# Layer-1 attention: extra tensor-engine matmuls that fill the steps between the last score products and the first expert tiles

A Trainium2 kernel in raw Bass, reviewed for correctness before it was run.

## The reference

~~~python
import numpy as np
import jax
import jax.numpy as jnp
def _softmax(x, axis=-1):
    return jax.nn.softmax(x, axis=axis)
def _gelu(x):
    return jax.nn.gelu(x, approximate=True)
def _silu(x):
    return jax.nn.silu(x)
def _sigmoid(x):
    return jax.nn.sigmoid(x)
def _layernorm(x, axis=-1, eps=1e-05):
    m = jnp.mean(x, axis=axis, keepdims=True)
    v = jnp.var(x, axis=axis, keepdims=True)
    return (x - m) / jnp.sqrt(v + eps)
def _scatter_add(tgt, idx, src, axis=0):
    return tgt.at[idx].add(src)
def _segment_sum(src, seg, n):
    return jax.ops.segment_sum(src, seg, n)
kernel_name = 'mk_seq_postln_d2_jaxref_r8_027044'
def setup_inputs(seed: int=0):
    np.random.seed(seed)
    _w = jnp.asarray
    def _L0_attn_setup():
        import jax, jax.numpy as jnp
        import numpy as np
        FEATURE_DIM = 16
        NUM_HEADS = 16
        HEAD_DIM = 64
        R2 = float(np.sqrt(2.0))
        RD = float(np.sqrt(FEATURE_DIM))
        RRD = float(np.sqrt(RD))
        RMS_EPS = 1e-05
        def taylor_exp(x):
            x2 = (x[..., :, None] * x[..., None, :]).reshape(*x.shape[:-1], FEATURE_DIM * FEATURE_DIM) / R2
            ones = jnp.ones_like(x[..., :1])
            return jnp.concatenate([ones, x / RRD, x2 / RD], axis=-1)
        def _reference_tuple_inner(hidden_states, Wq, Wk, Wv, Wo, g_weight):
            b, l, _ = hidden_states.shape
            q = (hidden_states @ Wq.T).reshape(b, l, NUM_HEADS, FEATURE_DIM).transpose(0, 2, 1, 3)
            k = (hidden_states @ Wk.T).reshape(b, l, NUM_HEADS, FEATURE_DIM).transpose(0, 2, 1, 3)
            v = (hidden_states @ Wv.T).reshape(b, l, NUM_HEADS, HEAD_DIM).transpose(0, 2, 1, 3)
            qf = taylor_exp(q)
            kf = taylor_exp(k)
            A_qk = jnp.einsum('bhnd,bhmd->bhnm', qf, kf)
            A_qk = jnp.tril(A_qk)
            y = jnp.einsum('bhnm,bhme->bhne', A_qk, v)
            kv_state = jnp.einsum('bhnd,bhnf->bhfd', kf, v)[:, :, None]
            rms = jax.lax.rsqrt(jnp.mean(y * y, axis=-1, keepdims=True) + RMS_EPS)
            y = y * rms * g_weight
            y = y.transpose(0, 2, 1, 3).reshape(b, l, NUM_HEADS * HEAD_DIM)
            out = y @ Wo.T
            return (out, kv_state)
        key = jax.random.key(seed)
        ks = jax.random.split(key, 5)
        b, l, d_model = (4, 256, 128)
        inp = {'hidden_states': jax.random.normal(ks[0], (b, l, d_model), dtype=jnp.float32), 'Wq': jax.random.normal(ks[1], (FEATURE_DIM * NUM_HEADS, d_model), dtype=jnp.float32) * 0.02, 'Wk': jax.random.normal(ks[2], (FEATURE_DIM * NUM_HEADS, d_model), dtype=jnp.float32) * 0.02, 'Wv': jax.random.normal(ks[3], (NUM_HEADS * HEAD_DIM, d_model), dtype=jnp.float32) * 0.02, 'Wo': jax.random.normal(ks[4], (d_model, NUM_HEADS * HEAD_DIM), dtype=jnp.float32) * 0.02, 'g_weight': jnp.ones((HEAD_DIM,), dtype=jnp.float32)}
        return inp
    _L0_attn_in = _L0_attn_setup()
    def _L0_ffn_setup():
        import jax, jax.numpy as jnp
        import numpy as np
        D_MODEL = 128
        HIDDEN = 512
        N_ROUTING = 2
        key = jax.random.key(seed)
        ks = jax.random.split(key, 10)
        s = 0.02
        x = jax.random.normal(ks[0], (4, 512, D_MODEL), dtype=jnp.float32)
        gate_w = jax.random.normal(ks[1], (N_ROUTING, D_MODEL), dtype=jnp.float32) * s
        w1 = jax.random.normal(ks[2], (N_ROUTING, D_MODEL, HIDDEN), dtype=jnp.float32) * s
        b1 = jax.random.normal(ks[3], (N_ROUTING, HIDDEN), dtype=jnp.float32) * s
        w2 = jax.random.normal(ks[4], (N_ROUTING, HIDDEN, D_MODEL), dtype=jnp.float32) * s
        b2 = jax.random.normal(ks[5], (N_ROUTING, D_MODEL), dtype=jnp.float32) * s
        sw1 = jax.random.normal(ks[6], (D_MODEL, HIDDEN), dtype=jnp.float32) * s
        sb1 = jax.random.normal(ks[7], (HIDDEN,), dtype=jnp.float32) * s
        sw2 = jax.random.normal(ks[8], (HIDDEN, D_MODEL), dtype=jnp.float32) * s
        sb2 = jax.random.normal(ks[9], (D_MODEL,), dtype=jnp.float32) * s
        return {'x': x, 'gate_w': gate_w, 'w1': w1, 'b1': b1, 'w2': w2, 'b2': b2, 'sw1': sw1, 'sb1': sb1, 'sw2': sw2, 'sb2': sb2}
    _L0_ffn_in = _L0_ffn_setup()
    def _L1_attn_setup():
        import math
        import jax, jax.numpy as jnp
        import numpy as np
        D = 128
        NH = 16
        DH = D // NH
        def _rope(q, k, base=10000.0):
            half = q.shape[-1] // 2
            freqs = jnp.arange(half, dtype=q.dtype) / half
            theta = 1.0 / base ** freqs
            t = jnp.arange(q.shape[-2], dtype=q.dtype)
            ang = t[:, None] * theta[None, :]
            cos = jnp.cos(ang)[None, None, :, :]
            sin = jnp.sin(ang)[None, None, :, :]
            def rot(x):
                x1, x2 = (x[..., :half], x[..., half:])
                return jnp.concatenate([x1 * cos - x2 * sin, x1 * sin + x2 * cos], axis=-1)
            return (rot(q), rot(k))
        key = jax.random.key(seed)
        k1, k2, k3 = jax.random.split(key, 3)
        x = jax.random.normal(k1, (2, 256, D), dtype=jnp.float32)
        s = 1.0 / math.sqrt(D)
        W_qkv = jax.random.normal(k2, (D, 3 * D), dtype=jnp.float32) * s
        W_o = jax.random.normal(k3, (D, D), dtype=jnp.float32) * s
        return {'x': x, 'W_qkv': W_qkv, 'W_o': W_o}
    _L1_attn_in = _L1_attn_setup()
    def _L1_ffn_setup():
        import jax, jax.numpy as jnp
        import numpy as np
        B, S, D, F, E, K = (2, 256, 128, 256, 8, 2)
        key = jax.random.key(seed)
        ks = jax.random.split(key, 5)
        scale = 0.02
        return {'x': jax.random.normal(ks[0], (B, S, D), dtype=jnp.float32), 'Wg': jax.random.normal(ks[1], (E, D), dtype=jnp.float32) * scale, 'W1': jax.random.normal(ks[2], (E, F, D), dtype=jnp.float32) * scale, 'W2': jax.random.normal(ks[3], (E, F, D), dtype=jnp.float32) * scale, 'W3': jax.random.normal(ks[4], (E, D, F), dtype=jnp.float32) * scale}
    _L1_ffn_in = _L1_ffn_setup()
    _d = {'L0_attn_hidden_states': _L0_attn_in['hidden_states'], 'L0_attn_Wq': _L0_attn_in['Wq'], 'L0_attn_Wk': _L0_attn_in['Wk'], 'L0_attn_Wv': _L0_attn_in['Wv'], 'L0_attn_Wo': _L0_attn_in['Wo'], 'L0_attn_g_weight': _L0_attn_in['g_weight'], 'L0_ffn_gate_w': _L0_ffn_in['gate_w'], 'L0_ffn_w1': _L0_ffn_in['w1'], 'L0_ffn_b1': _L0_ffn_in['b1'], 'L0_ffn_w2': _L0_ffn_in['w2'], 'L0_ffn_b2': _L0_ffn_in['b2'], 'L0_ffn_sw1': _L0_ffn_in['sw1'], 'L0_ffn_sb1': _L0_ffn_in['sb1'], 'L0_ffn_sw2': _L0_ffn_in['sw2'], 'L0_ffn_sb2': _L0_ffn_in['sb2'], 'L1_attn_W_qkv': _L1_attn_in['W_qkv'], 'L1_attn_W_o': _L1_attn_in['W_o'], 'L1_ffn_Wg': _L1_ffn_in['Wg'], 'L1_ffn_W1': _L1_ffn_in['W1'], 'L1_ffn_W2': _L1_ffn_in['W2'], 'L1_ffn_W3': _L1_ffn_in['W3']}
    _x0 = _d['L0_attn_hidden_states']
    _d['L0_attn_hidden_states'] = jax.random.normal(jax.random.fold_in(jax.random.key(seed), 1), (8, 256, 128), dtype=_x0.dtype)
    del _x0
    return _d
def reference(L0_attn_hidden_states, L0_attn_Wq, L0_attn_Wk, L0_attn_Wv, L0_attn_Wo, L0_attn_g_weight, L0_ffn_gate_w, L0_ffn_w1, L0_ffn_b1, L0_ffn_w2, L0_ffn_b2, L0_ffn_sw1, L0_ffn_sb1, L0_ffn_sw2, L0_ffn_sb2, L1_attn_W_qkv, L1_attn_W_o, L1_ffn_Wg, L1_ffn_W1, L1_ffn_W2, L1_ffn_W3):
    def _L0_attn_ref(hidden_states, Wq, Wk, Wv, Wo, g_weight):
        import jax, jax.numpy as jnp
        import numpy as np
        FEATURE_DIM = 16
        NUM_HEADS = 16
        HEAD_DIM = 64
        R2 = float(np.sqrt(2.0))
        RD = float(np.sqrt(FEATURE_DIM))
        RRD = float(np.sqrt(RD))
        RMS_EPS = 1e-05
        def taylor_exp(x):
            x2 = (x[..., :, None] * x[..., None, :]).reshape(*x.shape[:-1], FEATURE_DIM * FEATURE_DIM) / R2
            ones = jnp.ones_like(x[..., :1])
            return jnp.concatenate([ones, x / RRD, x2 / RD], axis=-1)
        def _reference_tuple_inner(hidden_states, Wq, Wk, Wv, Wo, g_weight):
            b, l, _ = hidden_states.shape
            q = (hidden_states @ Wq.T).reshape(b, l, NUM_HEADS, FEATURE_DIM).transpose(0, 2, 1, 3)
            k = (hidden_states @ Wk.T).reshape(b, l, NUM_HEADS, FEATURE_DIM).transpose(0, 2, 1, 3)
            v = (hidden_states @ Wv.T).reshape(b, l, NUM_HEADS, HEAD_DIM).transpose(0, 2, 1, 3)
            qf = taylor_exp(q)
            kf = taylor_exp(k)
            A_qk = jnp.einsum('bhnd,bhmd->bhnm', qf, kf)
            A_qk = jnp.tril(A_qk)
            y = jnp.einsum('bhnm,bhme->bhne', A_qk, v)
            kv_state = jnp.einsum('bhnd,bhnf->bhfd', kf, v)[:, :, None]
            rms = jax.lax.rsqrt(jnp.mean(y * y, axis=-1, keepdims=True) + RMS_EPS)
            y = y * rms * g_weight
            y = y.transpose(0, 2, 1, 3).reshape(b, l, NUM_HEADS * HEAD_DIM)
            out = y @ Wo.T
            return (out, kv_state)
        return _reference_tuple_inner(hidden_states, Wq, Wk, Wv, Wo, g_weight)[0]
    def _L0_ffn_ref(x, gate_w, w1, b1, w2, b2, sw1, sb1, sw2, sb2):
        import jax, jax.numpy as jnp
        import numpy as np
        D_MODEL = 128
        HIDDEN = 512
        N_ROUTING = 2
        B, S, D = x.shape
        xf = x.reshape(-1, D)
        gate_scores = xf @ gate_w.T
        gate_probs = jax.nn.softmax(gate_scores, axis=-1)
        top1 = jnp.argmax(gate_probs, axis=-1)
        one_hot = jax.nn.one_hot(top1, N_ROUTING, dtype=xf.dtype)
        masked = xf[None, :, :] * one_hot.T[:, :, None]
        h = jax.nn.relu(jnp.einsum('end,edh->enh', masked, w1) + b1[:, None, :])
        expert_out = jnp.einsum('enh,ehd->end', h, w2) + b2[:, None, :]
        routing_output = expert_out.sum(axis=0)
        shared = jax.nn.relu(xf @ sw1 + sb1) @ sw2 + sb2
        return (routing_output + shared).reshape(B, S, D)
    def _L1_attn_ref(x, W_qkv, W_o):
        import math
        import jax, jax.numpy as jnp
        import numpy as np
        D = 128
        NH = 16
        DH = D // NH
        def _rope(q, k, base=10000.0):
            half = q.shape[-1] // 2
            freqs = jnp.arange(half, dtype=q.dtype) / half
            theta = 1.0 / base ** freqs
            t = jnp.arange(q.shape[-2], dtype=q.dtype)
            ang = t[:, None] * theta[None, :]
            cos = jnp.cos(ang)[None, None, :, :]
            sin = jnp.sin(ang)[None, None, :, :]
            def rot(x):
                x1, x2 = (x[..., :half], x[..., half:])
                return jnp.concatenate([x1 * cos - x2 * sin, x1 * sin + x2 * cos], axis=-1)
            return (rot(q), rot(k))
        B, T, d = x.shape
        qkv = x @ W_qkv
        q, k, v = jnp.split(qkv, 3, axis=-1)
        q = q.reshape(B, T, NH, DH).transpose(0, 2, 1, 3)
        k = k.reshape(B, T, NH, DH).transpose(0, 2, 1, 3)
        v = v.reshape(B, T, NH, DH).transpose(0, 2, 1, 3)
        q, k = _rope(q, k)
        att = jnp.einsum('bhtd,bhsd->bhts', q, k) / math.sqrt(DH)
        mask = jnp.triu(jnp.full((T, T), -jnp.inf, dtype=att.dtype), 1)
        att = att + mask
        w = jax.nn.softmax(att, axis=-1)
        y = jnp.einsum('bhts,bhsd->bhtd', w, v)
        y = y.transpose(0, 2, 1, 3).reshape(B, T, d)
        return y @ W_o
    def _L1_ffn_ref(x, Wg, W1, W2, W3):
        import jax, jax.numpy as jnp
        import numpy as np
        B, S, D, F, E, K = (2, 256, 128, 256, 8, 2)
        k = K
        scores = jnp.einsum('bsd,ed->bse', x, Wg)
        topk_scores, topk_idx = jax.lax.top_k(scores, k)
        topk_probs = jax.nn.softmax(topk_scores, axis=-1)
        h1 = jnp.einsum('bsd,efd->bsef', x, W1)
        h2 = jnp.einsum('bsd,efd->bsef', x, W2)
        hidden = jax.nn.silu(h1) * h2
        expert_out = jnp.einsum('bsef,edf->bsed', hidden, W3)
        onehot = jax.nn.one_hot(topk_idx, scores.shape[-1], dtype=x.dtype)
        gating = jnp.einsum('bsk,bske->bse', topk_probs, onehot)
        return jnp.einsum('bse,bsed->bsd', gating, expert_out)
    x = L0_attn_hidden_states
    x = _layernorm(x + _L0_attn_ref(x, L0_attn_Wq, L0_attn_Wk, L0_attn_Wv, L0_attn_Wo, L0_attn_g_weight), axis=-1)
    x = _layernorm(x + _L0_ffn_ref(x, L0_ffn_gate_w, L0_ffn_w1, L0_ffn_b1, L0_ffn_w2, L0_ffn_b2, L0_ffn_sw1, L0_ffn_sb1, L0_ffn_sw2, L0_ffn_sb2), axis=-1)
    x = _layernorm(x + _L1_attn_ref(x, L1_attn_W_qkv, L1_attn_W_o), axis=-1)
    x = _layernorm(x + _L1_ffn_ref(x, L1_ffn_Wg, L1_ffn_W1, L1_ffn_W2, L1_ffn_W3), axis=-1)
    return x
_drawn_inputs = setup_inputs
def setup_inputs(seed=0):
    import zlib
    import numpy as np
    out = dict(_drawn_inputs(seed))
    spreads = {'L0_attn_g_weight': (1.0, 0.2)}
    factors = {'L0_ffn_b1': 6.127,
     'L0_ffn_sb1': 8.0,
     'L1_ffn_Wg': 8.0,
     'L1_ffn_W1': 8.0,
     'L1_ffn_W2': 8.0,
     'L1_ffn_W3': 8.0}
    for name, (base, spread) in spreads.items():
        noise = np.random.default_rng([zlib.crc32(name.encode()), seed]).standard_normal(out[name].shape)
        drawn = base * np.exp(spread * noise) if base else spread * noise
        out[name] = jnp.asarray(drawn.astype(out[name].dtype))
    for name, factor in factors.items():
        out[name] = (out[name] * factor).astype(out[name].dtype)
    return out
~~~

## The kernel before

This version passed the check below.

Parts that the change does not touch are left out, as marked.

~~~python
from contextlib import ExitStack
import numpy as np
import concourse.bass as bass
from concourse import mybir
F32 = mybir.dt.float32
F32R = mybir.dt.float32r
BF16 = mybir.dt.bfloat16
U32 = mybir.dt.uint32
ACT = mybir.ActivationFunctionType
ALU = mybir.AluOpType
AX = mybir.AxisListType
P = 128
D = 128
NB, L = 8, 256
N = NB * L
NT = N // P
LN_EPS = 1e-5
H0, FD, E0 = 16, 16, 64
NPAIR = H0 // 2
RMS_EPS = 1e-5
SW = 384
HID, NE0 = 512, 3
HC = HID // P
# ... lines 24 to 26 left out
BT = 512
NBLK = N // BT
TB = BT // P
ROW = D + 2
ROWS = NE1 * N + 4 * P
LISTED = (4, 6, 7)
LIST_TILES = (13, 8, 18)
LIST_FROM = (0, 13, 21)
TILES = sum(LIST_TILES)
LONGEST = max(LIST_TILES)
EXPERT_LOADS = [k for first, n in zip(LIST_FROM, LIST_TILES) for k in range(first, first + n, 4)]
RING = 8
Y_RING = 16
GROUPS = ((0, 1), (2, 3), (4,), (5,), (6,), (7,))
GROUP_OF = {b: n for n, batches in enumerate(GROUPS) for b in batches}
# ... lines 42 to 47 left out
def attention0(nc, mem, dr):
    X, RES, in_f0 = mem["X"], mem["RES"], mem["in_f0"]
    ctx = ExitStack()
    with ctx:
        sb = lambda n, s, d=F32: ctx.enter_context(nc.sbuf_tensor(n, s, d))
        sem = lambda n: mem["scope"].enter_context(nc.semaphore(n))
# ... lines 54 to 76 left out
        V = sb("a0_V", [P, 2, 2, H0 * E0])
        UA = sb("a0_UA", [P, 4, 2, SW])
        Y = sb("a0_Y", [P, 2, NPAIR, L])
        Y2 = sb("a0_Y2", [P, 2, NPAIR, L])
        YN = sb("a0_YN", [P, NPAIR, L])
# ... lines 82 to 91 left out
        S = [ctx.enter_context(nc.psum_tensor(f"a0_S{i}", [P, 2, 512], F32)) for i in range(2)]
        YP = ctx.enter_context(nc.psum_tensor("a0_YP", [P, 512], F32))
        PJ = [ctx.enter_context(nc.psum_tensor(f"a0_PJ{i}", [P, 512], F32)) for i in range(2)]
        MI = ctx.enter_context(nc.psum_tensor("a0_MI", [P, 512], F32))
# ... lines 96 to 120 left out
        QUADS = NPAIR // 2
        LASTB = NB - 1
# ... lines 123 to 198 left out
        def _(act):
# ... lines 200 to 215 left out
            def copy_y(m):
                b, p = divmod(m, QUADS)
                act.wait_ge(y_ready, m + 1)
                act.activation(Y[:, b % 2, 2 * p:2 * p + 2, :].rearrange("p j n -> p (j n)"), YP[:, :], ACT.Copy)
                if b >= 2 and p == 0:
                    act.wait_ge(sum_ready, b - 1)
                act.activation(Y2[:, b % 2, 2 * p:2 * p + 2, :].rearrange("p j n -> p (j n)"), YP[:, :], ACT.Square).then_inc(y2_ready, 1)
            def root(b):
                act.wait_ge(sum_read, b + 1)
# ... lines 225 to 345 left out
        def _(pe):
# ... lines 347 to 393 left out
            def attend(m):
# ... lines 395 to 399 left out
                for j in (2 * p, 2 * p + 1):
                    pe.wait_ge(a_ready, b * NPAIR + j + 1)
                    at = j % 2 * L
                    for t in range(2):
                        for par in range(2):
                            h = 2 * j + par
                            cols = slice(0, L) if t == 0 else slice(L, SW)
                            i = pe.matmul(YP[64 * par:64 * par + 64, at + t * P:at + L], V[:, b % 2, t, h * E0:(h + 1) * E0],
                                          UA[:, j % 4, par, cols], start=(t == 0), stop=(t == 1), skip_group_check=True)
                i.then_inc(y_ready, 1)
            def sums(b):
# ... lines 411 to 417 left out
                for k in range(NPAIR):
                    q = 32 * (k % 4)
                    i = pe.matmul(sum_bank(b)[q:q + 32, 0:L], sum_sel[:, k, :], Y2[:, b % 2, k, :],
                                  start=(k < 4), stop=(k >= 4), skip_group_check=True)
                i.then_inc(sum_ready, 1)
            def spread(b, g):
# ... lines 424 to 438 left out
                for k in range(2):
                    i = pe.matmul(spread_bank(b, g)[:, k * L:(k + 1) * L], exp_sel[:, 2 * g + k, :], rr_parts[:, :],
                                  start=(k == 0), stop=True, skip_group_check=True)
                i.then_inc(spread_ready, 1)
            def output(b, t):
# ... lines 444 to 569 left out
def feed_forward0(nc, mem, dr):
    X = mem["X"]
    NC = NE0 * HC
    ctx = ExitStack()
    with ctx:
        sb = lambda n, s, d=F32: ctx.enter_context(nc.sbuf_tensor(n, s, d))
        sem = lambda n: mem["scope"].enter_context(nc.semaphore("f0_" + n))
# ... lines 577 to 593 left out
        T = [ctx.enter_context(nc.psum_tensor(f"f0_T{i}", [P, 512], F32)) for i in range(2)]
        G = ctx.enter_context(nc.psum_tensor("f0_G", [P, 512], F32))
        HP = [ctx.enter_context(nc.psum_tensor(f"f0_H{i}", [P, 512], F32)) for i in range(3)]
        O = [ctx.enter_context(nc.psum_tensor(f"f0_O{i}", [P, 512], F32)) for i in range(2)]
# ... lines 598 to 791 left out
BUFS = 4
# ... lines 793 to 894 left out
def route_onehot(dve, mem, n):
    r, tt = mem["route"], group_tiles(n)
    T = tt.stop - tt.start
# ... lines 898 to 902 left out
def route_chosen(dve, mem, n):
    r, tt = mem["route"], group_tiles(n)
    T = tt.stop - tt.start
# ... lines 906 to 913 left out
def route_rank(pe, mem, n, bank):
    r, tt = mem["route"], group_tiles(n)
    T = tt.stop - tt.start
# ... lines 917 to 920 left out
    at = 32
    i = pe.matmul(bank[:, at:at + T * NE1], r["before_b"][:, :], sel[:, tt, :].rearrange("p t e -> p (t e)"), start=True, stop=False, skip_group_check=True)
    for t in range(T - 1):
        rest, col = T - 1 - t, at + (t + 1) * NE1
        i = pe.matmul(bank[:, col:col + rest * NE1].rearrange("p (t e) -> p t e", e=NE1), r["ones_b"][:, :],
                      sel[:, tt.start + t, None, :].to_broadcast([P, rest, NE1]), start=False, stop=(n == 0 and t == T - 2), skip_group_check=True)
    if n >= 1:
        i = pe.matmul(bank[:, at:at + T * NE1].rearrange("p (t e) -> p t e", e=NE1), r["ones_b"][:, :],
                      cum[:, n, None, :].to_broadcast([P, T, NE1]), start=False, stop=True, skip_group_check=True)
    if GROUPS[n][-1] in LISTED:
        i = pe.matmul(bank[:, 96:96 + NE1], r["ones_b"][:, :], cum[:, n + 1, :], start=False, stop=True, skip_group_check=True)
    i.then_inc(mem["rk_ready"], 1)
def route_exp(pool, mem, n):
# ... lines 934 to 944 left out
def route_held(dve, mem, n):
    r, tt = mem["route"], group_tiles(n)
    T = tt.stop - tt.start
# ... lines 948 to 952 left out
def route_place(dve, mem, n):
    r, tt = mem["route"], group_tiles(n)
    T = tt.stop - tt.start
# ... lines 956 to 1119 left out
def attention1(nc, mem, dr):
    X = mem["X"]
    NH = NB * H1
    AHEAD = 23
    ctx = ExitStack()
    with ctx:
        sb = lambda n, s, d=F32: ctx.enter_context(nc.sbuf_tensor("a1_" + n, s, d))
        sem = lambda n: mem["scope"].enter_context(nc.semaphore("a1_" + n))
# ... lines 1128 to 1137 left out
        PT = mem["f1_w"][:, 0:8 * SW].rearrange("p (h n) -> p h n", n=SW)
# ... lines 1139 to 1155 left out
                                   ("sel", [P, NT, NE1], BF16), ("cum", [P, len(GROUPS) + 1, NE1], BF16),
                                   ("half", [P, NE1], F32), ("dlt", [P, NT], F32), ("ex", [P, NT], F32), ("e_base", [P, NT], F32),
                                   ("den", [P, NT], F32), ("pos", [P, NT, 2], U32), ("posf", [P, 8], F32),
                                   ("warm", [P, 1], F32), ("n_mean", [P, 2], F32), ("n_bias", [P, 2], F32),
                                   ("count", [1, 3, NE1], F32), ("tiles", [1, 3, NE1], F32),
                                   ("left", [1, NE1], F32), ("part", [1, NE1, NE1], F32), ("ends", [1, NE1], F32),
                                   ("hop", [1, NE1], F32), ("reach", [1, NE1], F32), ("expert", [1, LONGEST], F32),
                                   ("start", [1, LONGEST], F32), ("room", [1, NE1], F32),
                                   ("taken", [1, NE1 + 1], F32), ("ahead", [1, LONGEST], F32),
                                   ("tile_w", [1, TILES], U32), ("tile_row", [1, TILES], U32)):
            r[name] = sb("r_" + name, shape, dtype)
        r["top"] = mem["f1_w"][:, 8 * SW + 6 * ROW:8 * SW + 6 * ROW + 8 * NT].rearrange("p (t e) -> p t e", e=8)
        old_b = mem["b2"][:, :, :].rearrange("p e d -> p (e d)")
        at = 0
        for name, n in (("sc", NT), ("oh", 8), ("prod", 8), ("rb", 4)):
            r[name] = old_b[:, at:at + n * NE1].rearrange("p (n e) -> p n e", e=NE1)
            at += n * NE1
        mem["aim"] = sb("aim", [P, Y_RING], U32)
        mem["rxT"] = mem["w2"][:, 10:12, :].rearrange("p b d -> p (b d)")
        old_v = V1[:, 0:2, :, :, :].rearrange("p a t h c -> p (a t h c)")
        mem["xs"] = old_v[:, 0:RING * ROW].rearrange("p (k c) -> p k c", c=ROW)
        mem["ys"] = mem["f1_w"][:, 0:Y_RING * D].rearrange("p (k c) -> p k c", c=D)
        at = RING * ROW
        for name, n, m in (("past", LONGEST, NE1), ("jump", LONGEST, NE1), ("over", NE1, 16)):
            r[name] = old_v[0:1, at:at + n * m].rearrange("p (n m) -> p n m", m=m)
            at += n * m
        for e, name in enumerate(("tsg", "thid", "thT")):
            mem[name] = mem["w1"][:, e, :].rearrange("p (k f) -> p k f", k=2)
        mem["txh"] = mem["w1_h"][:, 0, 0:2 * P].rearrange("p (k n) -> p k n", k=2)
        mem["xs_half"] = mem["rope"][:, :, D:2 * D]
        mem["txl"] = mem["w1_h"][:, 1, 0:2 * P].rearrange("p (k n) -> p k n", k=2)
        S = [ctx.enter_context(nc.psum_tensor(f"a1_S{i}", [P, 512], F32)) for i in range(2)]
        ST = [ctx.enter_context(nc.psum_tensor(f"a1_ST{i}", [P, 512], F32)) for i in range(2)]
        YP = ctx.enter_context(nc.psum_tensor("a1_YP", [P, 512], F32))
        PJ = ctx.enter_context(nc.psum_tensor("a1_PJ", [P, 512], F32))
        TR = ctx.enter_context(nc.psum_tensor("a1_TR", [P, 512], F32))
        MI = ctx.enter_context(nc.psum_tensor("a1_MI", [P, 512], F32))
        mem["TH"], mem["XT"], mem["HT"], mem["TO"] = S, ST[0], ST[1], (YP, MI)
        consts, route_set, in_route = sem("consts"), sem("route_set"), sem("in_route")
        mem["in_route"] = (in_route, 16 * len(fixed_parts))
        stacked, fixed, zeroed = mem["stacked"], mem["fixed"], mem["zeroed"]
        pj_read = sem("pj_read")
        s_ready, max_done = sem("s_ready"), sem("max_done")
        mm_ready = sem("mm_ready")
        mxh_ready, mx_ready = sem("mxh_ready"), sem("mx_ready")
        mt_ready, mT_ready = sem("mt_ready"), sem("mT_ready")
        m_rows = sem("m_rows")
        st_ready, e_ready, p_ready, p_cut = (sem(n) for n in "st_ready e_ready p_ready p_cut".split())
        y_ready, yq_ready = sem("y_ready"), sem("yq_ready")
        yt_ready, den_ready, yn_ready = sem("yt_ready"), sem("den_ready"), sem("yn_ready")
        mem["last_yn"], mem["last_yq"] = (yn_ready, NH // 4), (yq_ready, NH // 4)
        z_ready, yT_ready = sem("z_ready"), sem("yT_ready")
        o_ready = sem("o_ready")
        res_ready, var_ready, rstd_ready = (sem(n) for n in "res_ready var_ready rstd_ready".split())
        block, before, x_final = mem["block"], mem["before"], mem["x_done"]
        PREP = {0: "x", 4: "q", 8: "k", 17: "v"}
        PREP_AHEAD = AHEAD + 20
        EARLY = 2
        FIRST_V = -14
        MAX = 4
        AV, TQ = 3, 6
        Z_AT = (30, 46, 62, 78, 94, 110, 120, 134)
        OUT_AT = (33, 49, 65, 81, 97, 113, 124, 136)
        TURN = (40, 56, 72, 88, 104, 119, 130, 140)
        GATE = (43, 59, 75, 91, 107, 122, 132, 142)
        TOP = (60, 92, 108, 123, 133, 143)
        INDEX = (61, 93, 109, 124, 133, 143)
        INDEX_REST = (62, 94)
        ONEHOT = (63, 95, 109, 124, 133, 143)
        CHOSEN = (64, 96, 109, 124, 133, 143)
        COUNT = (65, 97, 109, 124, 133, 143)
        RANK = (67, 99, 113, 127, 136, 145)
        BASE = (68, 100, 114, 128, 137, 146)
        HELD = (69, 101, 114, 128, 137, 146)
        PLACE = (70, 102, 114, 128, 137, 146)
        PROB = (71, 103, 115, 129, 137, 146)
        WEIGH = (72, 104, 115, 129, 137, 146)
        LIST = (120, 138, 147)
        SEND = (range(74, 82, 2), range(82, 90, 2), (105, 106, 107, 109), (110, 111, 113, 114), range(117, 121),
                range(130, 134), range(138, 142), (147, 147, 147, 147))
        PARTS = [*range(135, 138), *range(142, 147), *range(148, 148 + TILES - 8)]
        TILE = 130
        FIRST, LAST = -AHEAD, PARTS[-1] + 1
        ALONE = 4 * ((NH - AHEAD + 5) // 4)
        DVE_ZERO = 104
        def rank_bank(n):
            return TR if n in (1, 2, 4) else PJ
        def turn_bank(b):
            return PJ if b == 5 else TR
        def s_bank(h):
            return (S + ST)[h % 4] if h < AHEAD else S[h % 2]
        def st_bank(g):
            return (ST + S)[g % 4] if g >= ALONE else ST[g % 2]
        def prep_at(g, lag=0):
            for at, k in PREP.items():
                b, off = divmod(g + PREP_AHEAD - lag - at, H1)
                if off == 0 and EARLY * (k != "v") + (k == "v") <= b < NB:
                    return b, k
            if g - lag == FIRST_V:
                return 0, "v"
            return None, ""
        def scores_at(g):
            return g + AHEAD if 0 <= g + AHEAD < NH else None
        def maxima_at(g, lag=MAX):
            b, k = divmod(g + AHEAD - (H1 - 1) - lag, H1)
            return b if k == 0 and 0 <= b < NB else None
        def head_at(g):
            return g if 0 <= g < NH else None
        def quad_at(g, lag):
            q, k = divmod(g - 3 - lag, 4)
            return q if k == 0 and 0 <= q < NH // 4 else None
        def step_in(table, g):
            return table.index(g) if g in table else None
        def turned_at(g, lag):
            return step_in(Z_AT, g - lag)
        def out_at(g, lag):
            return step_in(OUT_AT, g - lag)
        def sends_at(g):
            return [(b, m) for b in range(NB) for m, at in enumerate(SEND[b]) if at == g]
        def tile_at(g, lag):
            return g - lag - TILE if 0 <= g - lag - TILE < TILES else None
        @block.sync
        def _(sp):
            sp.wait_ge(*before)
            sp.wait_ge(zeroed, 4)
            prep_stack(sp, mem, 1, 0)
            prep_fixed(sp, mem, 1)
            for name in fixed_parts:
                dma_in(sp, r[name][(slice(None),) * len(r[name].shape)], dr[name], in_route)
            for g in range(FIRST, LAST):
                if maxima_at(g) is not None:
                    b = maxima_at(g)
                    sp.wait_ge(mT_ready, b + 1)
                    sp.dma_start(q4[b % BUFS][4:P:32, :].bitcast(F32), mT[:, :].bitcast(F32)).then_inc(m_rows, 16)
                if g == DVE_ZERO - 16:
                    sp.wait_ge(mem["rb_ready"], 2 * NB)
                    sp.wait_ge(mem["ra_ready"], 2 * NB)
                    dma_in(sp, keep, dr["keep"], in_route)
                b, k = prep_at(g, 3)
                if k in ("q", "k"):
                    t = "qk".index(k)
                    if b >= BUFS:
                        sp.wait_ge(st_ready, (b - BUFS + 1) * H1)
                    elif t == 0:
                        sp.wait_ge(stacked, stacked_by(b - 1))
                        prep_fixed(sp, mem, b)
                    prep_stack(sp, mem, b, t)
            for k in range(TILES):
                tile_load(sp, mem, k)
        @block.gpsimd
        def _(pool):
            pool.wait_ge(*before)
            def zero_buffer(n):
                pool.memset(q4[n][:, :].bitcast(F32), 0.0).then_inc(zeroed, 1)
                pool.memset(k4[n][:, :].bitcast(F32), 0.0).then_inc(zeroed, 1)
            pool.wait_ge(*x_final)
            pool.memset(q4[1][:, :].bitcast(F32), 0.0).then_inc(zeroed, 1)
            pool.memset(neg_half[:, :], -0.5)
            pool.memset(V1[:, :, :, :, :], 0.0).then_inc(consts, 1)
            pool.wait_ge(consts, 1)
            pool.memset(V1[:, :, :, :, 8:9], 1.0).then_inc(consts, 1)
            pool.wait_ge(zeroed, 4)
            zero_buffer(2)
            pool.memset(mem["route"]["e_base"][:, :], float(np.e))
            for g in range(FIRST, LAST):
                if head_at(g) is not None and g < DVE_ZERO:
                    pool.wait_ge(e_ready, g + 1)
                    v = PT[:, g % 8, :].rearrange("p (a c n) -> p a c n", a=3, c=1)[:, 0:3:2, 0, :]
                    pool.affine_select(out=v, in_=v, compare_op=ALU.is_ge, fill=0.0, base=0,
                                       pattern=[[0, 2], [1, P]], channel_multiplier=-1).then_inc(p_ready, 1)
                b, k = prep_at(g, 1)
# ... lines 1327 to 1347 left out
        def _(act):
# ... lines 1349 to 1357 left out
            for g in range(FIRST, LAST):
# ... lines 1359 to 1378 left out
                if quad_at(g, AV + 1) is not None:
                    q = quad_at(g, AV + 1)
                    act.wait_ge(y_ready, q + 1)
                    if q >= 2:
                        act.wait_ge(yt_ready, q - 1)
                    act.activation(Yq[:, q % 2, :], YP[:, 0:L], ACT.Copy).then_inc(yq_ready, 1)
                if head_at(g) is not None:
                    act.wait_ge(st_ready, g + 1)
                    if g >= 8:
                        act.wait_ge(y_ready, (g - 8) // 4 + 1)
                    act.activation(PT[:, g % 8, :], st_bank(g)[:, 0:SW], ACT.Exp, scale=D1 ** -0.5).then_inc(e_ready, 1)
                if g == NH - 1:
                    act.activation(r["warm"][:, :], neg_half[:, 0:1], ACT.Silu)
                if turned_at(g, 1) is not None:
# ... lines 1393 to 1538 left out
        TR_USES, PJ_USES = use_order()
        @block.tensor
        def _(pe):
# ... lines 1542 to 1566 left out
            def score_pair(h):
                heads = [n for n in (h, h + 1) if n < AHEAD]
                if h % H1 == 0:
                    pe.wait_ge(stacked, stacked_by(h // H1))
# ... lines 1571 to 1577 left out
                for n in heads:
                    sq, sk = operands(n)
                    pe.matmul(s_bank(n)[:, 0:L], sq[:, P:L], sk[:, 0:L], start=True, stop=False, skip_group_check=True)
                for n in heads:
                    sq, sk = operands(n)
                    pe.matmul(s_bank(n)[:, L:SW], sq[:, 0:P], sk[:, 0:P], start=False, stop=False, skip_group_check=True)
                for n in heads:
                    pe.matmul(s_bank(n)[:, P:SW], mem["ident_b"][:, :], mem["mask_b"][:, :], start=False, stop=True, skip_group_check=True).then_inc(s_ready, 1)
                for _ in range(10 if h < 4 else 2):
                    pe.matmul(YP[:, 0:256], mem["ident_b"][:, :], mem["mask_b"][:, 0:256], start=True, stop=True)
            def prepare(g):
                b, k = prep_at(g)
# ... lines 1590 to 1603 left out
            def scores(g, odd):
                h = scores_at(g)
                if h is not None and h < AHEAD and h % 2 == 0:
                    score_pair(h)
                h = h if h is not None and h >= AHEAD else None
                if h is not None:
                    b, hh = divmod(h, H1)
# ... lines 1611 to 1618 left out
                if head_at(g) is not None:
# ... lines 1620 to 1623 left out
                    if ALONE <= g < ALONE + 4:
                        pe.wait_ge(e_ready, g - 1)
                        pe.wait_ge(max_done, NH)
                    elif g >= 2:
                        pe.wait_ge(e_ready, g - 3 if g >= ALONE else g - 1)
                    else:
                        pe.wait_ge(max_done, AHEAD)
                    rows = slice(64 * par, 64 * par + 64)
                    qq, kk = q4[b % BUFS][rows, j * L:(j + 1) * L], k4[b % BUFS][rows, j * L:(j + 1) * L]
                if h is not None and odd:
                    pe.matmul(S[h % 2][:, P:SW], mem["ident_b"][:, :], mem["mask_b"][:, :], start=True, stop=False, skip_group_check=True)
                if h is not None:
                    pe.matmul(S[h % 2][:, 0:L], sq[:, P:L], sk[:, 0:L], start=not odd, stop=False, skip_group_check=True)
                if head_at(g) is not None:
                    pe.matmul(st_bank(g)[:, 0:L], kk[:, 0:P], qq[:, 0:L], start=True, stop=True)
                if h is not None:
                    i = pe.matmul(S[h % 2][:, L:SW], sq[:, 0:P], sk[:, 0:P], start=False, stop=odd, skip_group_check=True)
                if h is not None and odd:
                    i.then_inc(s_ready, 1)
                if head_at(g) is not None:
                    pe.matmul(st_bank(g)[:, L:SW], kk[:, P:L], qq[:, P:L], start=True, stop=True).then_inc(st_ready, 1)
                if h is not None and not odd:
                    pe.matmul(S[h % 2][:, P:SW], mem["ident_b"][:, :], mem["mask_b"][:, :], start=False, stop=True, skip_group_check=True).then_inc(s_ready, 1)
                if h is not None:
                    if g < 4:
                        pe.matmul(YP[:, 0:256], mem["ident_b"][:, :], mem["mask_b"][:, 0:256], start=True, stop=True)
            def rest(g):
                if maxima_at(g) is not None:
                    b = maxima_at(g)
                    bank_free(TR_USES, ("m", b))
                    pe.wait_ge(mx_ready, b + 1)
                    for t in range(2):
                        i = pe.transpose(TR[0:32, t * P:(t + 1) * P], mx[:, t, :, :, :].rearrange("p r c j -> p (r c j)").bitcast(F32), ident[:, :])
                    i.then_inc(mt_ready, 1)
                q = quad_at(g, AV)
                if q is not None:
                    b = q // 4
                    if 4 * q < DVE_ZERO:
                        pe.wait_ge(p_ready, 4 * q + 4)
                    else:
                        pe.wait_ge(p_cut, 4 * q + 4 - DVE_ZERO)
                    pe.wait_ge(pj_read, b + 1)
                    if q >= 1:
                        pe.wait_ge(yq_ready, q)
                    for t in range(2):
                        for i4 in range(4):
                            hg = 4 * q + i4
                            cols = slice(0, L) if t == 0 else slice(L, SW)
                            i = pe.matmul(YP[32 * i4:32 * i4 + 32, t * P:L], V1[:, b % 4, t, hg % H1, :], PT[:, hg % 8, cols],
                                          start=(t == 0), stop=(t == 1), skip_group_check=True)
                    i.then_inc(y_ready, 1)
                q = quad_at(g, TQ)
                if q is not None:
                    pe.wait_ge(yq_ready, q + 1)
                    if q >= 1:
                        pe.wait_ge(yn_ready, q)
                    for t in range(2):
                        i = pe.transpose(MI[:, t * P:(t + 1) * P], Yq[:, q % 2, t * P:(t + 1) * P], ident[:, :])
                    i.then_inc(yt_ready, 1)
                b = turned_at(g, 0)
                if b is not None:
                    bank_free(TR_USES, ("z", b))
                    pe.wait_ge(yn_ready, 4 * (b + 1))
                    for t in range(2):
                        i = pe.transpose(TR[:, t * P:(t + 1) * P], yn[:, b % 2, t, :], ident[:, :])
                    i.then_inc(z_ready, 1)
                b = out_at(g, 0)
                if b is not None:
                    bank_free(PJ_USES, ("o", b))
                    pe.wait_ge(yT_ready, b + 1)
                    for t in range(2):
                        i = pe.matmul(PJ[:, t * D:(t + 1) * D], yT[:, t * P:(t + 1) * P], mem["a1_wo"][:, :], start=True, stop=True)
                    i.then_inc(o_ready, 1)
                k = tile_at(g, 2)
                if k is not None:
                    if k == 0:
                        expert.update(tile_experts(nc, pe, mem, 0))
                    tile_up(pe, mem, k, expert[k])
                    if k + 1 in EXPERT_LOADS:
                        expert.update(tile_experts(nc, pe, mem, k + 1))
                if tile_at(g, 0) is not None:
                    if g == TILE:
                        pe.wait_ge(e_ready, NH)
                    tile_transpose(pe, mem, tile_at(g, 0))
                if tile_at(g, 3) is not None:
                    tile_turn(pe, mem, tile_at(g, 3))
                if tile_at(g, 4) is not None:
                    tile_down(pe, mem, tile_at(g, 4), expert[tile_at(g, 4)])
                b = step_in(TURN, g)
                if b is not None:
                    bank_free(TR_USES if turn_bank(b) is TR else PJ_USES, ("t", b))
                    route_transpose(pe, mem, b, turn_bank(b))
                b = step_in(GATE, g)
                if b is not None:
                    bank_free(PJ_USES, ("g", b))
                    route_gate(pe, mem, b, PJ)
                n = step_in(RANK, g)
                if n is not None:
                    bank_free(TR_USES if rank_bank(n) is TR else PJ_USES, ("r", n))
                    route_rank(pe, mem, n, rank_bank(n))
            for g in range(FIRST, LAST):
                if 0 <= g < NH and g % 2 == 0:
                    scores(g, False)
                    prepare(g)
                    rest(g)
                elif 0 <= g < NH:
                    prepare(g)
                    rest(g)
                    scores(g, True)
                else:
                    prepare(g)
                    scores(g, False)
                    rest(g)
def gather1(nc, mem, out):
    X = mem["X"]
    ctx = ExitStack()
    with ctx:
        sb = lambda n, s, d=F32: ctx.enter_context(nc.sbuf_tensor("f1_" + n, s, d))
        sem = lambda n: mem["scope"].enter_context(nc.semaphore("f1_" + n))
        both = mem["f1_w"][:, :].rearrange("p (k t d) -> p k t d", k=2, d=D)
        first, second = both[:, 0], both[:, 1]
        stats = sb("stats", [P, NBLK, TB, 6])
        mv = sb("mv", [P, NBLK, TB, 2])
        var = sb("var", [P, NBLK, TB])
        rms = sb("rms", [P, NBLK, TB])
        rstd = sb("rstd", [P, NBLK, TB])
        n_bias = sb("n_bias", [P, NBLK, TB])
        warm = sb("warm", [P, 1])
        norm_step, rms_ready, scale_ready, fin_ready, last_tiles, stored = (
            sem(n) for n in "norm_step rms_ready scale_ready fin_ready last_tiles stored".split())
        block = mem["block"]
        tiles = lambda i: slice(TB * i, TB * i + TB)
        LAST = NBLK - 1
        def fetch(eng, k):
            for n in range(4):
                eng.wait_ge(mem["y_sent"][n], 16 * len(range(n, TILES, 4)))
            rows = mem["parts"][4 * P + k * N:4 * P + (k + 1) * N, :].rearrange("(p t) d -> p t d", p=P)
            for i in range(NBLK):
                eng.dma_start(both[:, k, tiles(i), :], rows[:, tiles(i), :]).then_inc(mem["row_in"][i], 16)
        @block.sync
        def _(sp):
            fetch(sp, 0)
            for i in range(LAST):
                sp.wait_ge(fin_ready, i + 1)
                sp.dma_start(out[:, tiles(i), :], second[:, tiles(i), :]).then_inc(stored, 16)
            sp.wait_ge(fin_ready, NBLK)
            sp.wait_ge(last_tiles, 1)
            sp.dma_start(out[:, tiles(LAST), :], second[:, tiles(LAST), :]).then_inc(stored, 16)
            sp.wait_ge(stored, 16 * NBLK)
        @block.vector
        def _(dve):
            def spread(i):
                dve.wait_ge(rms_ready, i + 1)
                dve.reciprocal(rstd[:, i, :], rms[:, i, :]).then_inc(scale_ready, 1)
            def bias(i):
                dve.wait_ge(scale_ready, 2 * i + 1)
                dve.scalar_tensor_tensor(n_bias[:, i, :], mv[:, i, :, 0], -1.0, rstd[:, i, :], ALU.mult, ALU.mult).then_inc(scale_ready, 1)
            for i in range(NBLK):
                dve.wait_ge(mem["row_in"][i], 16 * len(range(i, TILES, 4)) + 32)
                dve.tensor_tensor(first[:, tiles(i), :], first[:, tiles(i), :], second[:, tiles(i), :], ALU.add).then_inc(norm_step, 1)
                if i >= 1:
                    spread(i - 1)
                dve.wait_ge(norm_step, 4 * i + 1)
                for t in range(TB):
                    k = dve.bn_stats(stats[:, i, t, :], first[:, TB * i + t, :])
                k.then_inc(norm_step, 1)
                if i >= 1:
                    bias(i - 1)
                dve.wait_ge(norm_step, 4 * i + 2)
                for t in range(TB):
                    k = dve.bn_aggr(mv[:, i, t, :], stats[:, i, t, :])
                k.then_inc(norm_step, 1)
                dve.wait_ge(norm_step, 4 * i + 3)
                dve.tensor_scalar(var[:, i, :], mv[:, i, :, 1], LN_EPS, None, ALU.add).then_inc(norm_step, 1)
            spread(LAST)
            bias(LAST)
            dve.wait_ge(scale_ready, 2 * NBLK)
            for t in range(1, TB):
                k = dve.tensor_scalar(second[:, TB * LAST + t, :], first[:, TB * LAST + t, :], rstd[:, LAST, t:t + 1], n_bias[:, LAST, t:t + 1], ALU.mult, ALU.add)
            k.then_inc(last_tiles, 1)
        @block.scalar
        def _(act):
            act.activation(warm[:, :], mem["ident"][:, 0:1], ACT.Sqrt)
            fetch(act, 1)
            def scaled(i, at):
                act.wait_ge(scale_ready, 2 * i + 2)
                for t in at:
                    k = act.activation(second[:, TB * i + t, :], first[:, TB * i + t, :], ACT.Identity, bias=n_bias[:, i, t:t + 1], scale=rstd[:, i, t:t + 1])
                return k
            for i in range(NBLK):
                if i >= 1:
                    scaled(i - 1, range(TB // 2))
                act.wait_ge(norm_step, 4 * i + 4)
                act.activation(rms[:, i, :], var[:, i, :], ACT.Sqrt).then_inc(rms_ready, 1)
                if i >= 1:
                    scaled(i - 1, range(TB // 2, TB)).then_inc(fin_ready, 1)
            scaled(LAST, range(1)).then_inc(fin_ready, 1)
def program(nc, dr, out):
    ctx = ExitStack()
    with ctx, nc.Block() as block:
        sb = lambda n, s, d=F32: ctx.enter_context(nc.sbuf_tensor(n, s, d))
        sem = lambda n: ctx.enter_context(nc.semaphore(n))
# ... lines 1826 to 1830 left out
        mem["rows"] = nc.dram_tensor("f1_rows", (ROWS, ROW), F32).ap()
        mem["parts"] = nc.dram_tensor("f1_parts", (4 * P + 2 * N, D), F32).ap()
# ... lines 1833 to 1850 left out
        with ctx2:
            sb = lambda n, s, d=F32: ctx2.enter_context(nc.sbuf_tensor(n, s, d))
            WC = 2 * NE1 * F1
            mem |= dict(f1_w=sb("f1_w", [P, WC]), f1_w_h=sb("f1_w_h", [P, WC], F32R), f1_w_l=sb("f1_w_l", [P, WC], F32R),
                        f1_w3=sb("f1_w3", [P, NE1 * FC1, D]), f1_wg=sb("f1_wg", [P, NE1]), iota8=sb("iota8", [P, NE1]),
                        a1_wqk=sb("a1_wqk", [P, 4 * P]), a1_wqk_h=sb("a1_wqk_h", [P, 4 * P], F32R), a1_wqk_l=sb("a1_wqk_l", [P, 4 * P], F32R),
                        a1_wv=sb("a1_wv", [P, P]), a1_wo=sb("a1_wo", [P, P]), rope=sb("rope", [P, 2, L]),
                        ident_b=sb("ident_b", [P, P], BF16), mask_b=sb("mask_b", [P, L], BF16))
            blank = mem["f1_w3"][:, :, :].rearrange("p c d -> p (c d)")[:, 0:4 * ROW]
            in_q, in_f1, in_l1, in_w3 = sem("in_q"), sem("in_f1"), sem("in_l1"), sem("in_w3")
            mem["in_w3"] = in_w3
            mem["rows_set"], mem["ln_step"], mem["own_steps"] = sem("rows_set"), sem("ln_step"), 0
            for name in ("x1_done rt_ready rxT_ready x2_ready rg_ready rsc_ready own_step dlt_ready ex_ready sel_ready rk_ready rk_read "
                         "pos_ready prob_ready listed txt_ready txh_ready txl_ready tup_ready tsg_ready thid_ready "
                         "tht_ready thc_ready tdn_ready tout_ready half_ready").split():
                mem[name] = ctx.enter_context(nc.semaphore("f1_" + name))
            mem["row_in"], mem["y_sent"] = ([ctx.enter_context(nc.semaphore(f"f1_{name}{n}")) for n in range(4)] for name in ("row_in", "y_sent"))
            mem["sent"] = [ctx.enter_context(nc.semaphore(f"f1_sent{n}")) for n in range(3)]
# ... lines 1869 to 1875 left out
            for name in "xt_ready xh_ready xl_ready xT_ready qk_ready v_ready ra_ready rb_ready rq_ready ch_ready cl_ready stacked zeroed".split():
                mem[name] = ctx.enter_context(nc.semaphore("a1_" + name))
            mem["fixed"] = [ctx.enter_context(nc.semaphore(f"a1_fixed{n}")) for n in range(BUFS)]
            names = ("f1_wg", "iota8", "a1_wv", "a1_wo", "rope", "ident_b", "mask_b")
            mem["rope_loaded"] = (in_l1, 16 * len(names))
            def load_layer1(sp):
# ... lines 1882 to 1900 left out
def layouts(i):
# ... lines 1902 to 1910 left out
    a["a0_g"] = f(np.tile(np.asarray(i["L0_attn_g_weight"]), 2).reshape(P, 1))
# ... lines 1912 to 1940 left out
    bf16 = mybir.dt.np(BF16)
    a["ident_b"] = np.eye(P).astype(bf16)
    a["mask_b"] = f(np.tile(np.where(n > m, -3e38, 0.0), (1, 2)).astype(bf16))
    h = lambda n: np.asarray(i["L1_ffn_" + n])
# ... lines 1945 to 1962 left out
def kernel(**inputs):
# ... lines 1964 to 1967 left out
    dr = {n: nc.dram_tensor("in_" + n, a.shape, mybir.dt.from_np(a.dtype), kind="ExternalInput").ap() for n, a in arrays.items()}
    out = nc.dram_tensor("out", (N, D), F32, kind="ExternalOutput").ap()
# ... lines 1970 to 1973 left out
~~~

## The change

Once the last scores are issued, the tensor engine has less work per step until the expert tiles start. The change keeps it busy through those steps so that its clock stays at the full rate. In every step of `BRIDGE` it issues four bf16 matmuls of the identity with the causal mask. They go into `YP[:, L:2 * L]`, columns that the attention output leaves unused, and nothing reads the result.

~~~diff
--- before.py
+++ after.py
@@ -1237,8 +1237,9 @@
         TILE = 130
         FIRST, LAST = -AHEAD, PARTS[-1] + 1
         ALONE = 4 * ((NH - AHEAD + 5) // 4)
         DVE_ZERO = 104
+        BRIDGE = range(NH - AHEAD + 1, TILE + 5)
         def rank_bank(n):
             return TR if n in (1, 2, 4) else PJ
         def turn_bank(b):
             return PJ if b == 5 else TR
@@ -1720,21 +1721,27 @@
                 n = step_in(RANK, g)
                 if n is not None:
                     bank_free(TR_USES if rank_bank(n) is TR else PJ_USES, ("r", n))
                     route_rank(pe, mem, n, rank_bank(n))
+            def unread(g):
+                for _ in range(4 if g in BRIDGE else 0):
+                    pe.matmul(YP[:, L:2 * L], mem["ident_b"][:, :], mem["mask_b"][:, :], start=True, stop=True, skip_group_check=True)
             for g in range(FIRST, LAST):
                 if 0 <= g < NH and g % 2 == 0:
                     scores(g, False)
                     prepare(g)
                     rest(g)
+                    unread(g)
                 elif 0 <= g < NH:
                     prepare(g)
                     rest(g)
+                    unread(g)
                     scores(g, True)
                 else:
                     prepare(g)
                     scores(g, False)
                     rest(g)
+                    unread(g)
 def gather1(nc, mem, out):
     X = mem["X"]
     ctx = ExitStack()
     with ctx:
~~~

## The check

The check is the build for the chip, then a run in the instruction-level simulator with its race detector on. The run must end, and the outputs must be finite and agree with the reference within bounds. The ways it can end:

A. it passes
B. a data race: two accesses to the same memory (SBUF, PSUM or DRAM) that nothing orders, a PSUM bank conflict among them
C. a semaphore race: a wait that different increments can meet, or an increment or clear that is not ordered with a wait and can change what the wait sees
D. deadlock or hang: instructions wait on each other for ever, whether the build finds the cycle, the simulator stops, or the run times out
E. NaN or inf turns up in an output or on the way
F. wrong values: finite, but they differ from the reference by more than the check allows
G. a read of memory that was never written or still holds another tile's data, or an access out of bounds
H. the build refuses the kernel: no space, an operand or instruction that the hardware rules do not allow, or a check of the builder such as low-precision accumulation
I. the chip stops the program with an error

## The review, before the run

**Range.** With `NH` = 8·16 = 128, `AHEAD` = 23 and `TILE` = 130, `BRIDGE` is `range(106, 135)`. That is 29 steps and 116 added matmuls. `unread(g)` is called once on each of the three branches, always after `rest(g)`. It waits on nothing and increments nothing.

**PSUM bank of YP (least trusted).** `YP` is `[P, 512]` fp32, exactly one 2 KiB bank. Attention output lies in columns 0:256 and the added matmuls write columns 256:512 of the same bank, on all 128 partitions. ScalarE reads the bank in `act.activation(Yq[:, q % 2, :], YP[:, 0:L], ACT.Copy).then_inc(yq_ready, 1)`.

The steps for quad q are:
- PE writes y at g = 4q+6 (`AV` = 3), and the last of those matmuls increments `y_ready`.
- ScalarE waits for `y_ready` ≥ q+1 and copies, at its step 4q+7.
- PE waits for `yq_ready` ≥ q+1 at g = 4q+9 (`TQ` = 6), before that step's `unread`.

The `unread` calls of steps 4q+6, 4q+7 and 4q+8 therefore lie between the increment that releases the reader and the wait that proves it has finished. For q = 25, y is written at g = 106, and `unread(106)` follows with no wait in between. The same window recurs for q = 25 to 31 (g = 106, 110, …, 130): 7 quads × 12 matmuls = 84 writes, nearly all of which nothing orders against the copy. The overlap is also likely in time. Four 256-column matmuls take about 430 ns warm, and the copy starts as soon as `y_ready` rises.

Byte ranges are disjoint, but that does not make it safe. The Trainium skill's "PSUM — Partial Sum Buffer" page says two engines must not access one bank in the same 32-partition quadrant at once, even at disjoint columns. It reports an error and corrupted reads when they do.

The visible older code keeps to whole-bank order. Its warm-up writes to `YP` stop at `if g < 4`, before the first y at g = 6. The next y waits for `yq_ready` ≥ q, and `TR` and `PJ` go through `bank_free`.

**End of the range.** `mem["TO"]` is `(YP, MI)`, and `tile_down` of tile 0 runs at g = 134. `unread(134)` follows it and may meet that tile's reader in the same way. The body of `tile_down` is not shown, so this is a second, weaker suspicion.

**Written bits.** `start=True` clears the bits of the whole bank in all four quadrants. Each y group opens at t = 0 and closes at t = 1 inside one `rest` call, and `unread` comes after it in PE order. No visible partial sum is cut. `skip_group_check=True` also turns off the group check for these matmuls.

**Operands.** `ident_b` is `[P, P]` bf16 and `mask_b` is `[P, L]` bf16. The output is `[128, 256]` fp32, within one bank. Both operands were loaded for the earlier score matmuls, and no visible alias reuses them.

**Numerics.** Each product is one mask element plus zeros, so 0 or about −3e38, which is finite. The y copy reads `0:L` only. `tile_down` presumably opens its own group with a start.

**Semaphores and hang.** No count changes and no wait is added. PE only runs a little longer per step, so there is no new cycle.

**Build.** Output to PSUM, bf16 inputs and 256 columns have the same form as the older `YP[:, 0:256]` matmuls, which passed.

The remaining doubt is whether the detector judges PSUM by bank or by bytes. By bytes alone the added writes would touch columns no one reads, and the version would pass.

Chances: A 23%, B 68%, C 1%, D 1%, E 1%, F 3%, G 1%, H 1%, I 1%.

Forecast: B.

## The result

The version failed with a data race.

~~~text
PsumBankConflict: PSUM bank conflict (core 0): Activation READ(a1_YP) and the earlier PE WRITE(a1_YP) both use PSUM bank 4, partitions 0-31, and nothing orders them: the earlier instruction is PE instruction #2459 and engine Activation is only synchronized with PE instructions through #2449. Two engines may not access one 2048-byte PSUM bank within the same 32-partition quadrant at the same time, reads included and whether or not their bytes overlap (here partitions 0-127 on PE and 0-127 on Activation): the bank is one single-ported RAM per partition and the hardware does not arbitrate. On trn2 the NEFF runs to completion and NRT reports TRAINIUM_NC_ERROR_TYPE_PSUM_COLLISION (NRT_EXEC_COMPLETED_WITH_ERR, code 1004), a colliding read can return corrupted data and a colliding Activation or DVE write is mostly dropped; measured for every pairing of a PE write, an Activation read or write and a DVE read or write in one block, clean across quadrants and across banks. Order the two with a semaphore wait, or put them on different banks. (neuron-cc's scheduler fences such pairs, in a pass concourse does not run; Tile serializes the accesses to each PSUM bank.)
Prior Instruction I-8777 :  PE Matmult out=[dt.float32@a1_YP_set+256:[[512, 128], [1, 256]]] in=[dt.bfloat16@mask_b_set:[[256, 128], [1, 256]], dt.bfloat16@ident_b_set:[[128, 128], [1, 128]]] start_tensor_calc=True stop_tensor_calc=True tile_size=(128, 128) tile_position=(0, 0) 
Current Instruction I-5265 : ACT Activation wait:S[a1_yt_ready]>=24 out=[dt.float32@w2_set+768:[[1536, 128], [1, 256]]] in=[dt.float32@a1_YP_set:[[512, 128], [1, 256]], 0, 1, 0] func=ActivationFunctionType.Copy  update:S[a1_yq_ready]++1
~~~

## The repair

A later version passed the same check. Against the failing version:

~~~diff
--- before.py
+++ after.py
@@ -1232,19 +1232,19 @@
         WEIGH = (72, 104, 115, 129, 137, 146)
         LIST = (120, 138, 147)
         SEND = (range(74, 82, 2), range(82, 90, 2), (105, 106, 107, 109), (110, 111, 113, 114), range(117, 121),
                 range(130, 134), range(138, 142), (147, 147, 147, 147))
         PARTS = [*range(135, 138), *range(142, 147), *range(148, 148 + TILES - 8)]
         TILE = 130
         FIRST, LAST = -AHEAD, PARTS[-1] + 1
         ALONE = 4 * ((NH - AHEAD + 5) // 4)
         DVE_ZERO = 104
-        BRIDGE = range(NH - AHEAD + 1, TILE + 5)
+        BRIDGE = range(ALONE + 4, TILE + 2)
         def rank_bank(n):
             return TR if n in (1, 2, 4) else PJ
         def turn_bank(b):
             return PJ if b == 5 else TR
         def s_bank(h):
             return (S + ST)[h % 4] if h < AHEAD else S[h % 2]
         def st_bank(g):
             return (ST + S)[g % 4] if g >= ALONE else ST[g % 2]
         def prep_at(g, lag=0):
@@ -1717,20 +1717,28 @@
                 b = step_in(GATE, g)
                 if b is not None:
                     bank_free(PJ_USES, ("g", b))
                     route_gate(pe, mem, b, PJ)
                 n = step_in(RANK, g)
                 if n is not None:
                     bank_free(TR_USES if rank_bank(n) is TR else PJ_USES, ("r", n))
                     route_rank(pe, mem, n, rank_bank(n))
             def unread(g):
-                for _ in range(4 if g in BRIDGE else 0):
-                    pe.matmul(YP[:, L:2 * L], mem["ident_b"][:, :], mem["mask_b"][:, :], start=True, stop=True, skip_group_check=True)
+                if g not in BRIDGE:
+                    return
+                h = g if g % 2 else g + 1
+                if h < NH:
+                    pe.wait_ge(e_ready, h - 3)
+                else:
+                    pe.wait_ge(e_ready, NH)
+                bank = st_bank(h) if h < NH else S[1]
+                for _ in range(4):
+                    pe.matmul(bank[:, 0:L], mem["ident_b"][:, :], mem["mask_b"][:, :], start=True, stop=True, skip_group_check=True)
             for g in range(FIRST, LAST):
                 if 0 <= g < NH and g % 2 == 0:
                     scores(g, False)
                     prepare(g)
                     rest(g)
                     unread(g)
                 elif 0 <= g < NH:
                     prepare(g)
                     rest(g)
~~~

## Which parts matter

Each of these was run through the same check:

- only the part of the repair at lines 1241 to 1241 (from `BRIDGE = range(NH - AHEAD + 1, TILE + 5)`) of the failing version: failed with a data race ("PsumBankConflict: PSUM bank conflict (core 0): PE WRITE(a1_YP) and the earlier Activation READ(a1_YP) both use PSUM bank 4, partitions 0-31, and nothing orders them: the earlier instruction is Activation instruction #444 and engine PE is only synchronized with Activation instructions through #442. Two engines may not access one 2048-byte PSUM bank within the same 32-partition quadrant at the same time, reads included and whether or not their bytes overlap (here partitions 0-127 on Activation and 0-127 on PE): the bank is one single-ported RAM per partiti")
- only the part of the repair at lines 1726 to 1727 (from `for _ in range(4 if g in BRIDGE else 0):`) of the failing version: failed with a data race ("PsumBankConflict: PSUM bank conflict (core 0): Activation READ(a1_ST1) and the earlier PE WRITE(a1_ST1) both use PSUM bank 3, partitions 0-31, and nothing orders them: the earlier instruction is PE instruction #2452 and engine Activation is only synchronized with PE instructions through #2439. Two engines may not access one 2048-byte PSUM bank within the same 32-partition quadrant at the same time, reads included and whether or not their bytes overlap (here partitions 0-127 on PE and 0-127 on Activation): the bank is one single-ported RAM per partition a")

## Why

**The fault.** The added line `pe.matmul(YP[:, L:2 * L], ...)` writes columns 256:512 of the bank whose columns 0:256 ScalarE copies out: `act.activation(Yq[:, q % 2, :], YP[:, 0:L], ACT.Copy).then_inc(yq_ready, 1)`. `YP` is `[P, 512]` fp32, one 2048-byte bank, and both sides span partitions 0-127. Nothing shown orders the added matmuls issued between a quad's `y_ready` increment and PE's later wait on `yq_ready` against that quad's copy.

**Order of events.** The message's copy waits for `S[a1_yt_ready]>=24`. The code says `act.wait_ge(yt_ready, q - 1)`, so q = 25.

- That quad's y matmuls run when g - 3 - `AV` = 4q, which is g = 106, the first step of `range(NH - AHEAD + 1, TILE + 5)`.
- The last of them increments `y_ready` to 26 and releases the copy. `unread(106)` follows with no wait.
- PE learns that the copy is done only at `pe.wait_ge(yq_ready, q + 1)`, at g = 4q + 9 = 109.
- So the `unread` calls of steps 106, 107 and 108 may run during the copy.
- The copy's other wait does not help. `yt_ready` ≥ 24 is met by quad 23's transposes at g = 101.

The message says that ScalarE is synchronized with PE through #2449, while the bridge matmul is #2459. The second partial run gives #2439 for ScalarE's knowledge before its read of `a1_ST1`. If that is head 105's `st_ready`, head 106's two score matmuls and quad 25's eight y matmuls end exactly at #2449. This count fits but is an inference. Which `unread` call holds #2459 depends on a left-out body.

**What the repair does.** It has two parts, and the runs show that neither is enough alone.

*Bank and wait.* `bank = st_bank(h)` with odd `h` puts the writes where head h's scores go next. From head `ALONE` = 108 on four banks rotate, so for h ≥ 112 the bank's last reader is the Exp of head h - 4. `pe.wait_ge(e_ready, h - 3)` proves that this Exp is finished. The next reader, the Exp of head h, waits for `st_ready` ≥ h + 1. That increment comes from `scores(h, True)`, after both `unread` calls in PE order. From step 112 on, both sides are then ordered. From g = 128 the bank is `S[1]`, after `e_ready` ≥ `NH`.

*Start of the range.* The new start is `ALONE + 4` = 112. With only the bank part, `BRIDGE` still begins at 106. There h = 107, and `st_bank(107)` is `ST[107 % 2]` = `ST[1]`, because below 108 only two banks alternate. The last reader is then head 105, which needs `e_ready` ≥ 106. The new wait asks for 104, and `scores(106)` asked for 105. This agrees with the failure on `a1_ST1`. Just after 108 the rotation is still filling: h = 109 follows head 107, again two back. From 112 the four-head distance holds, and `max_done` ≥ `NH` has already been awaited for the `S` banks in steps 108 to 111.

With only the new range, the writes still go to `YP`. That run failed on the same bank in the other order, a PE write after an unproved ScalarE read.

**Not settled.** The new end, `TILE + 2` = 132, stops just before the first `tile_up`, with `mem["TH"]` = `S`. No run tests the end separately, since each partial run stopped at a fault of its own. Whether step 134 would have met `tile_down`'s reader in `YP` is also not shown. `skip_group_check=True` remains in both versions, and the message does not turn on it.

## On a chip

Yes, it could do harm: the Trainium skill's "PSUM — Partial Sum Buffer" page reports that a TensorE write overlapping a ScalarE read in one bank and quadrant, at disjoint columns too, raises `PSUM_COLLISION` (status 1004) and mostly returns wrong data to the reader. Here the reader is the copy into `Yq`, so corrupted values could enter the attention output when the two really overlap in time. This rests on that page and the tool message; no chip run of this kernel is shown.

## The review in hindsight

The review was right about the fault, the place and the letter. The deciding step was to set three step numbers side by side for one quad: y written at 4q+6, copied at 4q+7, proved read at 4q+9. That showed `unread(106)` to `unread(108)` inside the window of q = 25, the quad in the message. It then refused the argument from disjoint columns by citing the bank × quadrant rule.

One small gap remains: it did not examine the copy's second wait, `act.wait_ge(yt_ready, q - 1)`. That wait also tracks PE progress and could have ordered the two. It does not, since quad 23's transposes at g = 101 already satisfy it. The 23% left on a pass came from not knowing whether the detector judges by bank or by bytes. The message shows that it judges by bank and quadrant, whatever the bytes.

## What to carry to other kernels

When filler matmuls are added whose result nobody reads, treat the output as a real write to the whole PSUM bank in the quadrants it writes, since unused columns of a bank and quadrant another engine reads are not free. Find the last and the next access to the bank by each other engine, read or write, and check that a wait before the filler covers the first and that the count the second waits for is reached only by an increment on the filler's last matmul or on a later matmul or transpose. Check too that the filler overwrites nothing still needed and that no accumulation group is open in the bank, since a matmul with `start=True` clears the written bits of the whole bank in the quadrants it writes. Where a bank rotation changes its period, recompute the wait's distance on both sides of the change. Here the distance of four heads was wrong for the two-bank rotation that came before.
